# A change to a kernel

A Trainium2 kernel in Tile. Each change is traced through the code before it is run; then its result is given, and at the end why.

## The inputs

From the reference program:

~~~python
kernel_name = 'mk_conv_preact_d2_conv_nhwc32_825e79'
~~~

The reference program's inputs, by name, type and shape:

~~~text
x: float32 [16, 256, 32, 32]
L0_conv_pos_embedding: float32 [1, 1024, 256]
L0_conv_w_qkv: float32 [256, 384]
L0_conv_w_out: float32 [128, 256]
L0_conv_b_out: float32 [256]
L0_conv_w_ff1: float32 [256, 128]
L0_conv_b_ff1: float32 [128]
L0_conv_w_ff2: float32 [128, 256]
L0_conv_b_ff2: float32 [256]
L0_conv_g1: float32 [256]
L0_conv_beta1: float32 [256]
L0_conv_g2: float32 [256]
L0_conv_beta2: float32 [256]
L1_conv_rel_h: float32 [1, 256, 1, 32]
L1_conv_rel_w: float32 [1, 256, 32, 1]
L1_conv_gate_w: float32 [256, 256, 3]
L1_conv_gate_b: float32 [256]
L1_conv_in_proj_w: float32 [1024, 256]
L1_conv_conv_w: float32 [512, 1, 4]
L1_conv_conv_b: float32 [512]
L1_conv_x_proj_w: float32 [144, 512]
L1_conv_dt_proj_w: float32 [512, 16]
L1_conv_dt_proj_b: float32 [512]
L1_conv_A_log: float32 [512, 64]
L1_conv_D: float32 [512]
L1_conv_out_proj_w: float32 [256, 512]
~~~

## The kernel

This version passes the check below.

~~~python
from contextlib import ExitStack
from functools import partial
from itertools import chain, cycle
import concourse.bass as bass
import concourse.tile as tile
from concourse import mybir
from concourse._compat import with_exitstack
from concourse.bass import ds, ts
from concourse.masks import make_identity
F32 = mybir.dt.float32
BF16 = mybir.dt.bfloat16
AF = mybir.ActivationFunctionType
ALU = mybir.AluOpType
AX = mybir.AxisListType
PSUM = bass.MemoryType.PSUM
DRAM = bass.MemoryType.DRAM
P = 128
C = 256
KC = C // P
L = 1024
HL = 512
NG = 16
HEADS, DH = 4, 32
INNER = HEADS * DH
NJ = L // P
DI = 512
ND = DI // P
NS = 64
RANK = 16
CONV = 4
SLOTS = 8
UNITS = ND * 4 * 2 * SLOTS
_COLS = {}
_n = 0
for _name, _w in (
    ("b_out", KC), ("b_ff2", KC), ("g1", KC), ("beta1", KC), ("g2", KC), ("beta2", KC),
    ("b_ff1", 1), ("conv_b", ND), ("dt_b", ND), ("D", ND),
    ("conv_w", ND * CONV), ("rel_h", KC * 32), ("rel_w", KC * 32), ("A_log", ND * NS),
):
    _COLS[_name] = (_n, _w)
    _n += _w
NV = _n
@with_exitstack
def attention_then_scan_kernel(
    ctx: ExitStack,
    tc: tile.TileContext,
    x: bass.AP,
    pos: bass.AP,
    w_qk: bass.AP,
    w_v: bass.AP,
    w_out: bass.AP,
    w_ff1: bass.AP,
    w_ff2: bass.AP,
    w_gate: bass.AP,
    w_in: bass.AP,
    w_x: bass.AP,
    w_dt: bass.AP,
    w_o: bass.AP,
    gate_bias: bass.AP,
    vecs: bass.AP,
    out: bass.AP,
):
    nc = tc.nc
    B = x.shape[0]
    def pool(name, bufs, **kw):
        return ctx.enter_context(tc.tile_pool(name=name, bufs=bufs, **kw))
    const = pool("const", 1)
    wts = pool("wts", 1)
    wide = pool("wide", 10)
    half = pool("half", 4)
    ptp = pool("ptp", 4)
    small = pool("small", 2)
    dutp = pool("dutp", 7)
    blk = pool("blk", 2)
    hst = pool("hst", 1)
    dram = pool("dram", 2, space=DRAM)
    dram1 = pool("dram1", 1, space=DRAM)
    aps = pool("aps", 2, space=PSUM)
    yps = pool("yps", 1, space=PSUM)
    accp = pool("accp", 1, space=PSUM)
    mm = pool("mm", 2, space=PSUM)
    beside = {"scan": False}
    alone, spare = cycle((mm, aps)), []
    def bank(src, name):
        return src.tile([P, HL], F32, name=name, tag="mm" if src is mm else "av")
    def free_bank(name):
        if spare:
            return spare.pop()
        if next(alone) is mm:
            return bank(mm, name)
        both = aps.tile([P, L], F32, name=name, tag="a")
        spare.append(both[:, hs(1)])
        return both[:, hs(0)]
    tables = {}
    def table(name):
        if name == "log" and tables.get("now") != name:
            nc.scalar.preload_act_table_set("natural_log_exp_and_others")
        tables["now"] = name
    def psum(name, dims=P):
        return (bank(mm, name) if beside["scan"] else free_bank(name))[:dims]
    three = cycle((mm, mm, accp))
    def psum3(name):
        return bank(next(three), name) if beside["scan"] else free_bank(name)
    def work(name, n=L):
        return wide.tile([P, L + 2 + CONV], F32, name=name, tag="wide")[:, :n]
    def hwork(name):
        return half.tile([P, HL], F32, name=name, tag="half")
    def hs(h):
        return ts(h, HL)
    NC = NV - ND * NS
    vec = const.tile([P, NC], F32, name="vec")
    nc.sync.dma_start(vec, vecs[:, :NC])
    def col(name, i=0, n=1):
        o, w = _COLS[name]
        assert i + n <= w
        return vec[:, o + i : o + i + n]
    gate_b = const.tile([1, C], F32, name="gate_b")
    nc.sync.dma_start(gate_b, gate_bias)
    one_row = const.tile([1, P], F32, name="one_row")
    nc.vector.memset(one_row, 1.0)
    ident = const.tile([P, P], F32, name="ident")
    make_identity(nc, ident)
    avg = const.tile([P, P], F32, name="avg")
    nc.vector.memset(avg, 1.0 / C)
    eps = const.tile([P, 1], F32, name="eps")
    nc.vector.memset(eps, 1e-5)
    cwh = const.tile([P, ND * CONV], F32, name="cwh")
    nc.vector.tensor_scalar(cwh, col("conv_w", 0, ND * CONV), 0.5, None, ALU.mult)
    cbh = const.tile([P, ND], F32, name="cbh")
    nc.vector.tensor_scalar(cbh, col("conv_b", 0, ND), 0.5, None, ALU.mult)
    a_neg = work("a_neg", ND * NS)
    nc.sync.dma_start(a_neg, vecs[:, NC:])
    nc.scalar.activation(a_neg, a_neg, AF.Exp)
    nc.vector.tensor_scalar(a_neg, a_neg, -1.0, None, ALU.mult)
    acol = const.tile([P, DI // 2], F32, name="acol")
    a2 = work("a2", 2 * P).rearrange("p (j n i) -> p j n i", j=2, i=2)
    for k in range(ND):
        ps = psum("acol_ps")[:, :64].rearrange("p (q s) -> p q s", q=4)
        nc.vector.memset(a2, 0.0)
        for j in range(2):
            nc.vector.tensor_copy(a2[:, j, :, j], a_neg[:, ts(k, NS)])
        for j in range(2):
            nc.tensor.matmul(
                ps, a2[:, j].rearrange("p n i -> p (n i)"),
                ident.rearrange("p (q j s) -> p q j s", q=4, j=2)[:, :, j],
                start=(j == 0), stop=(j == 1),
            )
        nc.scalar.copy(acol[:, ts(k, 64)].rearrange("p (q s) -> p q s", q=4), ps)
    pick = const.tile([P, 8, NS, 2], BF16, name="pick")
    for e in range(2):
        some = ident[ds(64 * e, 48), ds(64 * e, 48)].rearrange("p (r j i) -> p r i j", r=3, j=2)
        one = work("one", 16).rearrange("p (i j) -> p i j", j=2)[ds(64 * e, 48)]
        nc.vector.tensor_tensor(one, some[:, 0], some[:, 1], ALU.add)
        nc.vector.tensor_tensor(one, one, some[:, 2], ALU.add)
        nc.vector.tensor_copy(
            pick[ds(64 * e, 48)], one.unsqueeze(2).to_broadcast([48, 8, NS, 2])
        )
    par = const.tile([P, 2], F32, name="par")
    for j in range(2):
        nc.vector.tensor_reduce(par[:, j : j + 1], ident[:, j:P:2], AX.X, ALU.add)
    turn = const.tile([P, 8, 2, 8], F32, name="turn")
    grid = ident.rearrange("p (m x j) -> p x j m", x=8, j=2)
    for c in range(8):
        nc.vector.tensor_copy(turn[:, c], grid[:, c])
    wxd = const.tile([P, ND, 32], F32, name="wxd")
    nc.gpsimd.memset(wxd, 0.0)
    wdt4 = const.tile([P, DI], F32, name="wdt4")
    nc.gpsimd.memset(wdt4, 0.0)
    for d in range(ND):
        nc.sync.dma_start(wxd[:, d, :RANK], w_x[ts(d, P), :RANK])
        nc.sync.dma_start(wdt4[ds(32 * d, RANK)], w_dt)
    ones = dram1.tile([1, L], F32, name="ones", tag="ones")
    t = work("ones_s")[:1]
    nc.vector.memset(t, 1.0)
    nc.sync.dma_start(ones, t)
    rel = dram1.tile([C, L], F32, name="rel", tag="rel")
    for k in range(KC):
        t = work("rel_s").rearrange("p (i j) -> p i j", j=32)
        rh = col("rel_h", 32 * k, 32).unsqueeze(1).to_broadcast([P, 32, 32])
        rw = col("rel_w", 32 * k, 32).unsqueeze(2).to_broadcast([P, 32, 32])
        nc.vector.tensor_copy(t, rh)
        nc.vector.tensor_tensor(t, t, rw, ALU.add)
        nc.sync.dma_start(rel[ts(k, P), :], t)
    yb = yps.tile([P, HL], F32, name="yb", tag="yb")
    nc.vector.memset(yb, 0.0)
    cd = hst.tile([P, L // 16, 64], F32, name="cd", tag="cd")
    nc.gpsimd.memset(cd, 0.0)
    def weights(*specs):
        w = wts.tile([P, 4160], F32, name="w", tag="w")
        at, views, fetches = 0, [], []
        for src, k in specs:
            n = src.shape[-1]
            if k == 0:
                v = w[: src.shape[0], at : at + n]
                at += n
            else:
                v = w[:, at : at + k * n].rearrange("p (k e) -> p k e", k=k)
                src = src.rearrange("(k p) e -> p k e", p=P)
                at += k * n
            views.append(v)
            fetches.append(partial(nc.sync.dma_start, v, src))
        return views, fetches
    def along(steps, fetches):
        for share in steps:
            go = fetches.pop(0) if fetches else None
            if go:
                go()
            yield share
        assert not fetches
    def grouped(ap):
        return ap.rearrange("p (h g t) -> p h g t", g=NG, t=2)
    def over_group(s):
        return s.unsqueeze(1).unsqueeze(3).to_broadcast([P, L // (2 * NG), NG, 2])
    def group_norm(src, dst):
        def sum_of(part, s, k):
            view = part.rearrange("p (h g t) -> p g h t", g=NG, t=2)
            nc.vector.tensor_reduce(s[:, k, :], view, AX.XY, ALU.add)
        def mean_of(s, name):
            m = psum(f"{name}_ps")[:, :NG]
            for k in range(KC):
                nc.tensor.matmul(m, avg, s[:, k, :], start=(k == 0), stop=(k == KC - 1))
            return m
        per = C / (C * L / NG)
        s = small.tile([P, KC, NG], F32, name="gn_s", tag="gn_s")
        sum_of(src[0], s, 0)
        yield 1
        sum_of(src[1], s, 1)
        m = mean_of(s, "gn_m")
        yield 1
        s = small.tile([P, KC, NG], F32, name="gn_q", tag="gn_s")
        qs = []
        nc.vector.tensor_scalar(m, m, per, None, ALU.mult)
        for k in range(KC):
            nc.vector.tensor_tensor(grouped(dst[k]), grouped(src[k]), over_group(m), ALU.subtract)
            q = work("gn_sq")
            nc.scalar.activation(q, dst[k], AF.Square)
            qs.append(q)
            yield 1
        sum_of(qs[0], s, 0)
        yield 1
        sum_of(qs[1], s, 1)
        del qs, q
        v = mean_of(s, "gn_v")
        yield 1
        table("log")
        nc.scalar.activation(v, v, AF.Ln, bias=eps, scale=per)
        nc.scalar.activation(v, v, AF.Exp, scale=-0.5)
        yield 2.2
        for k in range(KC):
            nc.vector.tensor_tensor(grouped(dst[k]), grouped(dst[k]), over_group(v), ALU.mult)
            yield 0.6
    def layer_norm(src, dst, g, b):
        def mean_of(parts, name):
            m = psum3(name)
            for k in range(KC):
                nc.tensor.matmul(m, avg, parts[k], start=(k == 0), stop=(k == KC - 1))
            return m
        def centre(h, m):
            qs = []
            for k in range(KC):
                d = dst[k][:, hs(h)]
                nc.vector.tensor_tensor(d, src[k][:, hs(h)], m, ALU.subtract)
                q = hwork("ln_sq")
                nc.scalar.activation(q, d, AF.Square)
                qs.append(q)
            return qs
        m0 = mean_of([t[:, hs(0)] for t in src], "ln_m")
        yield 1.3
        m1 = mean_of([t[:, hs(1)] for t in src], "ln_m")
        yield 1.3
        q0 = centre(0, m0)
        yield 1
        vs = [mean_of(q0, "ln_v")]
        q1 = centre(1, m1)
        yield 1.2
        vs.append(mean_of(q1, "ln_v"))
        yield 1.3
        for v in vs:
            table("log")
            nc.scalar.activation(v, v, AF.Ln, bias=eps)
        for v in vs:
            nc.scalar.activation(v, v, AF.Exp, scale=-0.5)
        yield 2.5
        for h in range(2):
            for k in range(KC):
                d = dst[k][:, hs(h)]
                nc.vector.tensor_tensor(d, d, vs[h], ALU.mult)
                nc.scalar.activation(d, d, AF.Identity, bias=col(b, k), scale=col(g, k))
            yield 1.2
    state = [dict() for _ in range(B)]
    def fetch(to, src, k):
        t = work("xs")
        nc.sync.dma_start(t, src[ts(k, P), :])
        to.append(t)
    def fetches(to, src, n=KC):
        return [partial(fetch, to, src, k) for k in range(n)]
    def first_norm(b, besides=()):
        xs, tok = [], []
        kept = state[b]["kept"] = dram.tile([C, L], F32, name="kept", tag="kept")
        if "x" in state[b]:
            xs = state[b].pop("x")
        else:
            for go in fetches(xs, x[b]):
                go()
            yield 0.4
        gn = [work("gn") for _ in range(KC)]
        yield from along(group_norm(xs, gn), fetches(tok, pos) + [None] * 3 + list(besides))
        for k in range(KC):
            nc.gpsimd.tensor_tensor(tok[k], tok[k], gn[k], ALU.add)
            nc.sync.dma_start(kept[ts(k, P), :], tok[k])
            yield 0.6
    def attention_layer(b):
        (wqk_s, wv_s, wout_s, wff1_s, wff2_s), bring = weights(
            (w_qk, KC), (w_v, KC), (w_out, 1), (w_ff1, KC), (w_ff2, 1)
        )
        def bring_qk():
            for k in range(KC):
                src = w_qk[ts(k, P), :].rearrange("p (h s e) -> s p h e", h=HEADS, s=2)
                for i in range(2):
                    to = wqk_s[:, k, ts(i, P)].rearrange("p (h e) -> p h e", h=HEADS)
                    nc.sync.dma_start(to, src[i])
        bring[0] = bring_qk
        kept = state[b]["kept"]
        if "tok" not in state[b]:
            for go in fetches(state[b].setdefault("tok", []), kept):
                go()
            yield 1
        tok = state[b].pop("tok")
        xn = [work("xn") for _ in range(KC)]
        yield from along(layer_norm(tok, xn, "g1", "beta1"), bring)
        q4, k4 = work("q4"), work("k4")
        qas, kas = [], []
        def spaced(to, src, pair):
            t = work("sp")
            for e in range(2):
                nc.sync.dma_start(t[ds(2 * DH * e, DH)], src[ts(2 * pair + e, DH)])
            to.append(t)
        for i, (t, scale) in enumerate(((q4, DH**-0.5), (k4, 1.0))):
            for hf in range(2):
                ps = psum("qk_ps")
                for k in range(KC):
                    nc.tensor.matmul(
                        ps, wqk_s[:, k, ts(i, P)], xn[k][:, hs(hf)], start=(k == 0), stop=(k == KC - 1)
                    )
                nc.scalar.activation(t[:, hs(hf)], ps, AF.Copy, scale=scale)
                yield 1.5
        mx = small.tile([P, 2 * 2 * NJ], F32, name="mx", tag="mx")
        kd = hwork("kd")
        nc.vector.tensor_tensor(kd, k4[:, hs(0)], k4[:, hs(1)], ALU.subtract)
        waiting = []
        def maxima():
            for s, r, at in waiting:
                nc.vector.tensor_tensor_reduce(
                    r, s, r, 1.0, -3.0e38, ALU.add, ALU.max, mx[:, at : at + 1]
                )
            waiting.clear()
        def against(pair, e):
            o = 2 * DH * e + DH
            nc.sync.dma_start(kas[pair][o : o + 1], ones)
        to_space = [
            partial(spaced, to, src, pair)
            for pair in range(HEADS // 2) for to, src in ((qas, q4), (kas, k4))
        ] + [partial(against, pair, e) for pair in range(HEADS // 2) for e in range(2)]
        for c in range(2 * NJ):
            for g in range(2):
                maxima()
                pair = []
                for keys in (kd, k4[:, hs(1)]):
                    s = psum3("s_ps")
                    for e in range(2):
                        r = ts(2 * g + e, DH)
                        nc.tensor.matmul(
                            s[ts(e, 64)], q4[r, ts(c, 64)], keys[r], start=True, stop=True
                        )
                    pair.append(s)
                over = ptp.tile([P, HL], F32, name="over", tag="pt")
                nc.scalar.activation(over, pair[0], AF.Relu)
                waiting.append((pair[1], over, g * 2 * NJ + c))
                if to_space:
                    to_space.pop(0)()
                yield 1
        maxima()
        del q4, k4, to_space, kd, pair, s, keys, over
        neg = small.tile([P, HEADS * NJ], F32, name="neg", tag="neg")
        nc.vector.tensor_scalar(neg, mx, -1.0, None, ALU.mult)
        ps = psum("neg_ps", HEADS * NJ)[:, :P]
        nc.tensor.matmul(ps, neg, ident, start=True, stop=True)
        yield 1
        negt = hwork("negt")[: HEADS * NJ, :P]
        nc.scalar.copy(negt, ps)
        for h in range(HEADS):
            pair, e = divmod(h, 2)
            o = 2 * DH * e + DH
            nc.sync.dma_start(qas[pair][o : o + 1], negt[ts(pair, 2 * NJ), ts(e, 64)])
        yield 1
        vv = []
        for g in range(2):
            t = work("vv").rearrange("p (j h e) -> p j h e", j=NJ // 2, h=HEADS)
            nc.vector.memset(t[:, :, :, DH:], 1.0)
            ps = psum("v_ps").rearrange("p (j e) -> p j e", j=NJ // 2)
            for j in range(NJ // 2):
                for k in range(KC):
                    nc.tensor.matmul(
                        ps[:, j, :], xn[k][:, ts(g * (NJ // 2) + j, P)], wv_s[:, k, :],
                        start=(k == 0), stop=(k == KC - 1),
                    )
            nc.scalar.copy(t[:, :, :, :DH], ps.rearrange("p j (h d) -> p j h d", h=HEADS))
            vv.append(t)
            yield 2.2
        ao = sums = None
        av = None
        def evacuate(pair, hf, e):
            h, o = 2 * pair + e, 2 * DH * e
            nc.scalar.copy(ao[ts(h, DH), hs(hf)], av[o : o + DH])
            nc.scalar.copy(sums[ts(h, DH), hs(hf)], av[o + DH : o + 2 * DH])
        for pair in range(HEADS // 2):
            qa, ka = qas[pair], kas[pair]
            if pair == 0:
                ao, sums = work("ao"), work("sums")
            for hf in range(2):
                pts = []
                def values(j):
                    for e in range(2):
                        nc.tensor.matmul(
                            av[ts(e, 2 * DH)],
                            vv[j // (NJ // 2)][:, j % (NJ // 2), 2 * pair + e, :], pts[e],
                            start=(j == 0), stop=(j == NJ - 1),
                        )
                    pts.clear()
                for j in range(NJ):
                    scores = []
                    for e in range(2):
                        r = ds(2 * DH * e, DH + 1)
                        s = psum("st_ps")
                        nc.tensor.matmul(s, ka[r, ts(j, P)], qa[r, hs(hf)], start=True, stop=True)
                        scores.append(s)
                    if j == 1:
                        av = accp.tile([P, HL], F32, name="av", tag="av")
                    if pts:
                        values(j - 1)
                    for s in scores:
                        pt = ptp.tile([P, HL], F32, name="pt", tag="pt")
                        nc.scalar.activation(pt, s, AF.Exp)
                        pts.append(pt)
                    if j == 0 and hf == 1:
                        evacuate(pair, 0, 1)
                    yield 1.75
                values(NJ - 1)
                evacuate(pair, hf, 0)
                yield 1
            evacuate(pair, 1, 1)
            yield 1
        den = dram.tile([2, HEADS, L], F32, name="den", tag="den")
        nc.sync.dma_start(den[0], sums[::DH, :])
        few = small.tile([P, HEADS * L // P], F32, name="few", tag="few")
        rows = [den[i].rearrange("h (p c) -> (h p) c", c=HEADS * L // P) for i in range(2)]
        yield 1
        nc.sync.dma_start(few, rows[0])
        yield 1
        tok = []
        for go in fetches(tok, kept):
            go()
            yield 0.5
        yield 0.5
        nc.vector.reciprocal(few, few)
        yield 1
        nc.sync.dma_start(rows[1], few)
        yield 1
        for h in range(HEADS):
            nc.sync.dma_start(sums[ts(h, DH)], den[1, h : h + 1].partition_broadcast(DH))
            if h % 2 == 1:
                yield 0.5
        yield 0.5
        yield 0.5
        outs = []
        for hf in range(2):
            nc.vector.tensor_tensor(ao[:, hs(hf)], ao[:, hs(hf)], sums[:, hs(hf)], ALU.mult)
            for k in range(KC):
                for i, ps in outs:
                    if i == k:
                        t = tok[k][:, hs(0)]
                        nc.vector.scalar_tensor_tensor(t, ps, col("b_out", k), t, ALU.add, ALU.add)
            outs.clear()
            for k in range(KC):
                ps = psum("o_ps")
                nc.tensor.matmul(ps, wout_s[:, 0, ts(k, P)], ao[:, hs(hf)], start=True, stop=True)
                outs.append((k, ps))
            yield 1.3
        for k, ps in outs:
            t = tok[k][:, hs(1)]
            nc.vector.scalar_tensor_tensor(t, ps, col("b_out", k), t, ALU.add, ALU.add)
        del outs, ps
        yield 1.2
        xs = []
        xn = [work("xn2") for _ in range(KC)]
        yield from along(layer_norm(tok, xn, "g2", "beta2"), fetches(xs, x[b]))
        hdn = work("hdn")
        f1 = []
        for hf in range(2):
            nc.vector.tensor_tensor(xs[hf], xs[hf], tok[hf], ALU.add)
            ps = psum("f1_ps")
            for k in range(KC):
                nc.tensor.matmul(
                    ps, wff1_s[:, k, :], xn[k][:, hs(hf)], start=(k == 0), stop=(k == KC - 1)
                )
            f1.append(ps)
            yield 1.1
        for hf in range(2):
            table("gelu")
            nc.scalar.activation(hdn[:, hs(hf)], f1[hf], AF.Gelu, bias=col("b_ff1"))
        yield 2
        outs = []
        for hf in range(3):
            for k, ps in enumerate(outs):
                t = xs[k][:, hs(hf - 1)]
                nc.vector.scalar_tensor_tensor(t, ps, col("b_ff2", k), t, ALU.add, ALU.add)
            outs = []
            for k in range(KC if hf < 2 else 0):
                ps = psum("f2_ps")
                nc.tensor.matmul(ps, wff2_s[:, 0, ts(k, P)], hdn[:, hs(hf)], start=True, stop=True)
                outs.append(ps)
            yield 1.2
        state[b]["xs"] = xs
        state[b]["xr"] = dram.tile([C, L], F32, name="xr", tag="xr")
    def scan_inputs(b):
        st = state[b]
        (win_s, wg_s, wx_s), bring = weights(
            (w_in, KC), (w_gate.rearrange("c t o -> c (t o)"), KC), (w_x, ND)
        )
        wg_s = wg_s.rearrange("p k (t o) -> p k t o", t=3)
        xs = st.pop("xs")
        xp = [work("xp", L + 2) for _ in range(KC)]
        body = [t[:, 1 : L + 1] for t in xp]
        for t in xp:
            nc.vector.memset(t[:, 0:1], 0.0)
            nc.vector.memset(t[:, L + 1 : L + 2], 0.0)
        rels = []
        yield from along(
            group_norm(xs, body),
            [partial(nc.sync.dma_start, st["xr"][ts(k, P), :], xs[k]) for k in range(KC)]
            + fetches(rels, rel) + bring,
        )
        del xs
        for k in range(KC):
            nc.vector.tensor_tensor(body[k], body[k], rels[k], ALU.add)
            yield 0.6
        del rels
        zs = dram.tile([DI, L], F32, name="zs", tag="zs")
        ready = []
        def finish_z(keep=0):
            while len(ready) > keep:
                d, hf, z, t, ps = ready.pop(0)
                nc.vector.scalar_tensor_tensor(z[:, hs(hf)], t, 1.0, ps, ALU.add, ALU.mult)
                if hf == 1:
                    nc.sync.dma_start(zs[ts(d, P), :], z)
        for d in range(ND):
            z = work("z")
            for hf in range(2):
                finish_z(1)
                ps = psum3("z_ps")
                for k in range(KC):
                    nc.tensor.matmul(
                        ps, win_s[:, k, ds(DI + d * P, P)], body[k][:, hs(hf)],
                        start=(k == 0), stop=(k == KC - 1),
                    )
                t = hwork("z_t")
                table("tanh")
                nc.scalar.activation(t, ps, AF.Tanh, scale=0.5)
                ready.append((d, hf, z, t, ps))
                yield 1.3
        del z, t, ps
        us, ups = [], []
        ud = dram.tile([DI, L], F32, name="ud", tag="ud")
        gs = dram.tile([C, L], F32, name="gs", tag="gs")
        def project(d, hf):
            if hf == 0:
                ups.append(work("up", L + CONV - 1))
                nc.vector.memset(ups[d][:, : CONV - 1], 0.0)
                us.append(work("u"))
            ps = psum("u_ps")
            for k in range(KC):
                nc.tensor.matmul(
                    ps, win_s[:, k, ts(d, P)], body[k][:, hs(hf)],
                    start=(k == 0), stop=(k == KC - 1),
                )
            last = d * CONV + CONV - 1
            nc.scalar.copy(ups[d][:, ds(CONV - 1 + hf * HL, HL)], ps)
            nc.scalar.activation(
                us[d][:, hs(hf)], ps, AF.Identity,
                bias=cbh[:, d : d + 1], scale=cwh[:, last : last + 1],
            )
        def tap(d, t):
            i = d * CONV + t
            u = us[d]
            nc.vector.scalar_tensor_tensor(
                u, ups[d][:, t : t + L], cwh[:, i : i + 1], u, ALU.mult, ALU.add
            )
        gates = {}
        def gate(o, hf, q, k):
            if (hf, q, k) == (0, 0, 0):
                gates["g"] = work("g")
            if (q, k) == (0, 0):
                gates["ps"] = psum("g_ps")
            g, ps = gates["g"], gates["ps"]
            first = o * HL + hf * 2 + q
            for t in range(3):
                nc.tensor.matmul(
                    ps[:, ts(q, C)], xp[k][:, ds(first + t, P, 4)], wg_s[:, k, t, :],
                    start=(k == 0 and t == 0), stop=False,
                )
            if k < KC - 1:
                return
            nc.tensor.matmul(ps[:, ts(q, C)], one_row, gate_b, start=False, stop=True)
            if q == 1:
                table("tanh")
                nc.scalar.activation(g[:, hs(hf)], ps, AF.Tanh, scale=0.5)
                if hf == 1:
                    nc.sync.dma_start(gs[ts(o, P), :], g)
        finish_z()
        project(0, 0)
        yield 1
        project(0, 1)
        yield 1
        for d in range(ND):
            for t in range(2):
                tap(d, t)
                if d + 1 < ND:
                    project(d + 1, t)
                yield 1
            tap(d, 2)
            table("tanh")
            nc.scalar.activation(ups[d][:, :L], us[d], AF.Tanh)
            gate(d // 2, d % 2, 0, 0)
            yield 1
            gate(d // 2, d % 2, 0, 1)
            yield 1.5
            nc.vector.scalar_tensor_tensor(us[d], ups[d][:, :L], 1.0, us[d], ALU.add, ALU.mult)
            ups[d] = None
            nc.sync.dma_start(ud[ts(d, P), :], us[d])
            gate(d // 2, d % 2, 1, 0)
            yield 1
            gate(d // 2, d % 2, 1, 1)
            yield 1.5
        gates.clear()
        del xp, body
        dt, bc = work("dt"), work("bc")
        for hf in range(2):
            ps = psum("r_ps")
            for d in range(ND):
                nc.tensor.matmul(
                    ps[ts(d, 32)], wxd[:, d], us[d][:, hs(hf)], start=True, stop=True
                )
            nc.scalar.copy(dt[:, hs(hf)], ps)
            yield 1
            ps = psum("x_ps")
            for d in range(ND):
                nc.tensor.matmul(
                    ps, wx_s[:, d, RANK:], us[d][:, hs(hf)], start=(d == 0), stop=(d == ND - 1)
                )
                if d == 1:
                    yield 1.5
            nc.scalar.copy(bc[:, hs(hf)], ps)
            yield 1.5
        rows = dram.tile([2 * NS, L], F32, name="rows", tag="rows")
        nc.sync.dma_start(rows, bc)
        dps = dram.tile([ND * 3 * P, L], BF16, name="dps", tag="dps")
        dus = dram.tile([DI, L], F32, name="dus", tag="dus")
        dpv = dps.rearrange("(k q e p x) t -> k p e q x t", k=ND, q=4, e=2, p=3)
        def begin(d, hf):
            ps = psum("d_ps")
            nc.tensor.matmul(ps, wdt4[:, ts(d, P)], dt[:, hs(hf)], start=True, stop=True)
            e = hwork("sp_e")
            nc.scalar.activation(e, ps, AF.Abs, bias=col("dt_b", d))
            nc.scalar.activation(e, e, AF.Exp, scale=-1.0)
            return ps, e
        def more(d, ps, e):
            s = hwork("sp_s")
            nc.scalar.activation(s, e, AF.Copy, bias=1.0)
            nc.scalar.activation(ps, ps, AF.Relu, bias=col("dt_b", d))
            return ps, e, s
        def rest(ps, e, s):
            nc.vector.scalar_tensor_tensor(ps, s, 1.0, ps, ALU.subtract, ALU.subtract)
            nc.vector.tensor_tensor(ps, ps, e, ALU.subtract)
        table("log")
        items = [begin(0, 0)]
        yield 1
        for d in range(ND):
            items = [more(d, *items[0]), begin(d, 1)]
            yield 1.3
            items[1] = more(d, *items[1])
            rest(*items[0])
            yield 1.1
            rest(*items[1])
            for ps, e, s in items:
                table("log")
                nc.scalar.activation(s, s, AF.Ln)
            yield 1.3
            pc = [ptp.tile([P, L], BF16, name="pc", tag="pt") for _ in range(3)]
            for hf, (ps, e, s) in enumerate(items):
                nc.vector.tensor_tensor(ps, s, ps, ALU.subtract)
                nc.scalar.copy(pc[0][:, hs(hf)], ps)
            yield 1.1
            du = work("du")
            for hf, (ps, e, s) in enumerate(items):
                nc.vector.tensor_tensor(du[:, hs(hf)], us[d][:, hs(hf)], ps, ALU.mult)
            nc.sync.dma_start(dus[ts(d, P), :], du)
            yield 1.1
            for hf, (ps, e, s) in enumerate(items):
                nc.vector.tensor_tensor(ps, ps, pc[0][:, hs(hf)], ALU.subtract)
                nc.scalar.copy(pc[1][:, hs(hf)], ps)
            yield 1.1
            for hf, (ps, e, s) in enumerate(items):
                nc.vector.tensor_tensor(pc[2][:, hs(hf)], ps, pc[1][:, hs(hf)], ALU.subtract)
            items, ps, e, s = [], None, None, None
            for p in range(3):
                for e in range(2):
                    nc.sync.dma_start(dpv[d, p, e], pc[p][e:P:2])
            if d + 1 < ND:
                items = [begin(d + 1, 0)]
            yield 1.1
        st.update(zs=zs, gs=gs, ud=ud, rows=rows, dps=dps, dus=dus)
        st["ys"] = dram.tile([DI, L], F32, name="ys", tag="ys")
        yield 1
    GATE = ([0.6, 0.6, 0.4] * ND)[:-1] + [1.3] * 8 + [1]
    def gate_loads(b):
        st = state[b]
        (wo_s,), bring = weights((w_o, ND))
        ys, us, zs, gs, xs = [], [], [], [], []
        come = [
            partial(fetch, to, st[name], d)
            for d in range(ND) for to, name in ((ys, "ys"), (us, "ud"), (zs, "zs"))
        ]
        come.insert(1, bring[0])
        come += [
            partial(fetch, to, st[name], k) for k in range(KC) for to, name in ((gs, "gs"), (xs, "xr"))
        ]
        st["gate"] = ys, us, zs, gs, xs, wo_s, come[4:]
        return come[:4]
    def gate_and_store(b):
        if "gate" not in state[b]:
            for go in gate_loads(b):
                go()
        ys, us, zs, gs, xs, wo_s, come = state[b].pop("gate")
        for d in range(ND):
            come.pop(0)()
            nc.vector.scalar_tensor_tensor(us[d], us[d], col("D", d), ys[d], ALU.mult, ALU.add)
            ys[d] = None
            yield 0.6
            come.pop(0)()
            nc.gpsimd.tensor_tensor(us[d], us[d], zs[d], ALU.mult)
            zs[d] = None
            yield 0.6
            if d + 1 < ND:
                come.pop(0)()
                yield 0.4
        if b + 2 < B:
            come += fetches(state[b + 2].setdefault("tok", []), state[b + 2]["kept"])
        ready = []
        def finish():
            for o, hf, ps in ready:
                nc.vector.scalar_tensor_tensor(ps, gs[o][:, hs(hf)], 1.0, ps, ALU.add, ALU.mult)
                t = xs[o][:, hs(hf)]
                nc.vector.scalar_tensor_tensor(t, ps, 0.25, t, ALU.mult, ALU.add)
                if hf == 1:
                    nc.sync.dma_start(out[b, ts(o, P), :], xs[o])
            ready.clear()
        for o in range(KC):
            for hf in range(2):
                ps = psum3("m_ps")
                for q in range(2):
                    first = o * HL + hf * 2 + q
                    for d in range(ND):
                        nc.tensor.matmul(
                            ps[:, ts(q, C)], us[d][:, ds(first, P, 4)], wo_s[:, d, :],
                            start=(d == 0), stop=(d == ND - 1),
                        )
                    if q == 1:
                        finish()
                    if come:
                        come.pop(0)()
                    yield 1.3
                ready.append((o, hf, ps))
        finish()
        del ps
        yield 1
        state[b].clear()
    units = [
        (b, k, q, e, i)
        for b in range(B) for k in range(ND) for q in range(4) for e in range(2) for i in range(SLOTS)
    ]
    blocks, loaded, decays = {}, {}, {}
    now = {}
    def load(n):
        b, k, q, e, i = units[n]
        st = state[b]
        if (k, q, e, i) == (0, 0, 0, 0):
            bt = hst.tile([P, L], F32, name="bt", tag="bt")
            ct = hst.tile([P, L], F32, name="ct", tag="ct")
            for v, lo in ((bt, 0), (ct, NS)):
                src = st["rows"][lo : lo + NS, :]
                nc.sync.dma_start(v, src.unsqueeze(1).to_broadcast([NS, 2, L]))
            blocks[b] = {"bt": bt, "ct": ct}
        if i == 0:
            pieces = blk.tile([P, HL], BF16, name="pieces", tag="pieces")
            rows = ds(((k * 4 + q) * 2 + e) * 48, 48)
            for hf in range(2):
                nc.sync.dma_start(pieces[ds(64 * hf, 48)], st["dps"][rows, hs(hf)])
            blocks[b, k, q, e] = pieces
        du = dutp.tile([P, L], F32, name="dub", tag="dub")
        src = st["dus"][ts(k, P)].rearrange("(q j i e) c -> q e i j c", q=4, j=2, i=SLOTS)[q, e, i]
        nc.sync.dma_start(du, src.unsqueeze(0).to_broadcast([NS, 2, L]))
        loaded[n] = du
    def inputs(n):
        v = loaded[n]
        nc.gpsimd.tensor_tensor(v, v, blocks[units[n][0]]["bt"], ALU.mult)
    def decay(n):
        b, k, q, e, i = units[n]
        pieces = blocks[b, k, q, e]
        a = decays[n] = aps.tile([P, L], F32, name="a", tag="a")
        for hf in (1, 0):
            r = ds(64 * hf, 48)
            w = pick[r, i].rearrange("p n j -> p (n j)")
            nc.tensor.matmul(a[:, hs(hf)], w, pieces[r], start=True, stop=True)
        at = 64 * k + 16 * q + 2 * i + e
        nc.scalar.activation(a, a, AF.Exp, scale=acol[:, at : at + 1])
    def scan(n):
        b, k, q, e, i = units[n]
        if i == 0:
            now["h", e] = hst.tile([P, SLOTS, L], F32, name=f"h{e}", tag=f"h{e}")
        nc.vector.tensor_tensor_scan(
            now["h", e][:, i, :], decays.pop(n), loaded.pop(n), 0.0, ALU.mult, ALU.add
        )
    def spread_c(b, c):
        ct = blocks[b]["ct"].rearrange("p (a c x) -> p a c x", c=2, x=8)
        for j in range(2):
            nc.scalar.activation(
                cd[:, :, 48 * c + j : 48 * c + j + 15 : 2], ct[:, :, c],
                AF.Identity, scale=par[:, j : j + 1],
            )
    def outputs(b, k, q, e):
        hbuf = now["h", e]
        y2 = hst.tile([P, 4, 256], F32, name="y2", tag="y2")
        for r in range(4):
            for s in range(4):
                for c in range(2):
                    for g in range(4):
                        at = 256 * r + 64 * s + 16 * g + 8 * c
                        nc.tensor.matmul(
                            yb[ts(g, 32), ts(s, 64)],
                            cd[:, at // 16, ts(c, 32)], hbuf[:, :, at : at + 8],
                            start=(c == 0), stop=(c == 1),
                        )
                if s == 3:
                    nc.scalar.copy(y2[:, r], yb[:, :256])
                if s % 2 == 1:
                    yield
        some = yb[:, 256:384].rearrange("p (j m x) -> p x j m", j=2, m=8)
        for x in range(8):
            for r in range(4):
                nc.tensor.matmul(
                    some[ts(r, 32), x], y2[:, r, x:256:8], turn[:, x], start=True, stop=True
                )
        yo = blk.tile([P, P], F32, name="yo", tag="yo")
        nc.scalar.copy(yo, yb[:, 256:384])
        for _ in range(3):
            yield
        to = state[b]["ys"][ds(k * P + 32 * q, 32)].rearrange(
            "(j i e) (a c) -> e j a i c", j=2, e=2, a=16
        )
        for j in range(2):
            nc.sync.dma_start(to[e, j], yo[:, ts(j, 64)])
    def prepare(b):
        return chain(first_norm(b), attention_layer(b), scan_inputs(b))
    steps = list(prepare(0))
    def gap(share, rate):
        return share if share < 1 else max(1.0, share / rate)
    def rate_for(shares, room):
        lo, hi = 0.01, 10.0
        for _ in range(40):
            mid = (lo + hi) / 2
            lo, hi = (mid, hi) if sum(gap(w, mid) for w in shares) > room else (lo, mid)
        return hi
    AHEAD, LEAD = 6, 4
    beside["scan"] = True
    spare.clear()
    for n in range(AHEAD):
        load(n)
    for n in range(LEAD):
        inputs(n)
    for n in range(2):
        decay(n)
    running = []
    side, rate, due = iter(()), 1.0, 0.0
    for n, (b, k, q, e, i) in enumerate(units):
        at = n % UNITS
        if at == 0:
            parts = [prepare(b + 1)] if b + 1 < B else []
            total = steps * len(parts)
            if b > 0:
                if b + 1 < B:
                    parts = [
                        first_norm(b + 1, gate_loads(b - 1)), gate_and_store(b - 1),
                        attention_layer(b + 1), scan_inputs(b + 1),
                    ]
                else:
                    parts = [gate_and_store(b - 1)]
                total = total + GATE
            side = chain(*parts)
            rate, due = rate_for(total, UNITS - AHEAD - 3), 0.0
        if at == UNITS - AHEAD:
            for _ in side:
                pass
            if b + 2 < B:
                for go in fetches(state[b + 2].setdefault("x", []), x[b + 2]):
                    go()
        if n + AHEAD < len(units):
            load(n + AHEAD)
        if n + LEAD < len(units):
            inputs(n + LEAD)
        if n % UNITS == SLOTS:
            spread_c(b, 1)
        if i == 0 and n > 0:
            running.insert(0, outputs(*units[n - 1][:4]))
        for g in list(running):
            if next(g, g) is g:
                running.remove(g)
        if n % UNITS == SLOTS - 1:
            spread_c(b, 0)
        scan(n)
        if n + 2 < len(units):
            decay(n + 2)
        if at >= (1 if b + 1 < B else 8):
            due -= 1.0
            while due <= 0.0:
                due += gap(next(side, 1e9), rate)
    for g in running:
        for _ in g:
            pass
    for _ in outputs(*units[-1][:4]):
        pass
    beside["scan"] = False
    for _ in gate_and_store(B - 1):
        pass
    last = {}
    order = mybir.DependencyInfo(mybir.DependencyClass.NoSync, mybir.DependencyReason.DATA)
    queues = (
        mybir.EngineType.PE, mybir.EngineType.Activation,
        mybir.EngineType.DVE, mybir.EngineType.Pool,
    )
    for ins in list(nc.cur_bb.bb.instructions):
        if ins.engine in queues:
            if ins.engine in last:
                tc.add_manual_dep(ins, last[ins.engine], order, reason="program order")
            last[ins.engine] = ins.name
def kernel(**inputs):
    import numpy as np
    import concourse.bacc as bacc
    from concourse.bass_utils import run_bass_kernel_spmd
    a0 = {k[8:]: np.asarray(v) for k, v in inputs.items() if k.startswith("L0_conv_")}
    a1 = {k[8:]: np.asarray(v) for k, v in inputs.items() if k.startswith("L1_conv_")}
    x = np.asarray(inputs["x"])
    B = x.shape[0]
    def by_part(v, k):
        return v.reshape(k, P, -1).transpose(1, 0, 2).reshape(P, -1)
    qkv = a0["w_qkv"].reshape(C, 3, HEADS, DH)
    parts = {
        "b_out": by_part(a0["b_out"], KC), "b_ff2": by_part(a0["b_ff2"], KC),
        "g1": by_part(a0["g1"], KC), "beta1": by_part(a0["beta1"], KC),
        "g2": by_part(a0["g2"], KC), "beta2": by_part(a0["beta2"], KC),
        "b_ff1": by_part(a0["b_ff1"], 1),
        "conv_b": by_part(a1["conv_b"], ND), "dt_b": by_part(a1["dt_proj_b"], ND),
        "D": by_part(a1["D"], ND), "conv_w": by_part(a1["conv_w"], ND),
        "rel_h": by_part(a1["rel_h"], KC), "rel_w": by_part(a1["rel_w"], KC),
        "A_log": by_part(a1["A_log"], ND),
    }
    arrays = {
        "x": x.reshape(B, C, L),
        "pos": a0["pos_embedding"][0].T,
        "w_qk": qkv[:, :2].transpose(0, 2, 1, 3).reshape(C, 2 * INNER),
        "w_v": qkv[:, 2].reshape(C, INNER),
        "w_out": a0["w_out"],
        "w_ff1": a0["w_ff1"],
        "w_ff2": a0["w_ff2"],
        "w_gate": a1["gate_w"].transpose(1, 2, 0),
        "w_in": a1["in_proj_w"].T,
        "w_x": a1["x_proj_w"].T,
        "w_dt": a1["dt_proj_w"].T,
        "w_o": a1["out_proj_w"].T,
        "gate_bias": a1["gate_b"][None],
        "vecs": np.concatenate([parts[n] for n in _COLS], axis=1),
    }
    arrays = {f"in_{k}_dram": np.ascontiguousarray(v) for k, v in arrays.items()}
    nc = bacc.Bacc("TRN2", target_bir_lowering=False, num_devices=1)
    args = [
        nc.dram_tensor(k, v.shape, mybir.dt.from_np(v.dtype), kind="ExternalInput").ap()
        for k, v in arrays.items()
    ]
    args.append(nc.dram_tensor("out_0_dram", (B, C, L), F32, kind="ExternalOutput").ap())
    with tile.TileContext(nc) as tc:
        attention_then_scan_kernel(tc, *args)
    r = run_bass_kernel_spmd(nc, [arrays], core_ids=[0])
    return r.results[0]["out_0_dram"].reshape(x.shape)
~~~

## The check

Each version is built for the chip and then run in the instruction-level simulator with its race detector on. The run must end, and the outputs must be finite and agree with the reference within bounds. A version can fail by a data race, a semaphore race, a deadlock, NaN or inf, wrong values, a read of memory that it has not written, or a refusal by the build. The simulator fills memory that was never written with NaN and refuses most reads of bytes that still belong to an earlier tile. Tile gives a tile its slot at its first write; tiles of one tag take their slots in the order in which the code first writes them, while other ready work may be reordered; a deadlock over slots is found when the kernel is built. The race detector takes semaphore waits and drains, with what follows from them, as order. Queue order serves between TensorE's matmuls and transposes, except in the row-tile case below; on another engine it does not order a compute instruction's write after an earlier compute instruction's read, whatever the distance. It also counts as data races, when nothing orders them, two engines on one PSUM bank and 32-partition quadrant, reads included; two matmuls from different row tiles of one tiling mode into one bank and quadrant; and two Pool instructions in which different Q7 cores both read or both write the same 16 partitions, the cores being counted from each operand's start partition. A wait on an engine's compute instruction covers its earlier compute instructions. Most reads of SBUF or PSUM bytes last written under another tensor's name are refused, padding included.

## Change 1, to the kernel above

~~~diff
--- before.py
+++ after.py
@@ -70,7 +70,7 @@
     half = pool("half", 4)
     ptp = pool("ptp", 4)
     small = pool("small", 2)
-    dutp = pool("dutp", 7)
+    dutp = pool("dutp", 8)
     blk = pool("blk", 2)
     hst = pool("hst", 1)
     dram = pool("dram", 2, space=DRAM)
@@ -158,9 +158,9 @@
     par = const.tile([P, 2], F32, name="par")
     for j in range(2):
         nc.vector.tensor_reduce(par[:, j : j + 1], ident[:, j:P:2], AX.X, ALU.add)
-    turn = const.tile([P, 8, 2, 8], F32, name="turn")
-    grid = ident.rearrange("p (m x j) -> p x j m", x=8, j=2)
-    for c in range(8):
+    turn = const.tile([P, 16, 2, 4], F32, name="turn")
+    grid = ident.rearrange("p (m x j) -> p x j m", x=16, j=2)
+    for c in range(16):
         nc.vector.tensor_copy(turn[:, c], grid[:, c])
     wxd = const.tile([P, ND, 32], F32, name="wxd")
     nc.gpsimd.memset(wxd, 0.0)
@@ -794,8 +794,8 @@
         b, k, q, e, i = units[n]
         st = state[b]
         if (k, q, e, i) == (0, 0, 0, 0):
-            bt = hst.tile([P, L], F32, name="bt", tag="bt")
-            ct = hst.tile([P, L], F32, name="ct", tag="ct")
+            bt = dutp.tile([P, L], F32, name="bt", tag="dub")
+            ct = dutp.tile([P, L], F32, name="ct", tag="dub")
             for v, lo in ((bt, 0), (ct, NS)):
                 src = st["rows"][lo : lo + NS, :]
                 nc.sync.dma_start(v, src.unsqueeze(1).to_broadcast([NS, 2, L]))
@@ -831,34 +831,34 @@
             now["h", e][:, i, :], decays.pop(n), loaded.pop(n), 0.0, ALU.mult, ALU.add
         )
     def spread_c(b, c):
-        ct = blocks[b]["ct"].rearrange("p (a c x) -> p a c x", c=2, x=8)
+        ct = blocks[b]["ct"].rearrange("p (a c x) -> p a c x", c=2, x=16)
+        to = cd.rearrange("p (a c) w -> p a c w", c=2)
         for j in range(2):
             nc.scalar.activation(
-                cd[:, :, 48 * c + j : 48 * c + j + 15 : 2], ct[:, :, c],
+                to[:, :, c, 32 * c + j : 32 * c + j + 31 : 2], ct[:, :, c],
                 AF.Identity, scale=par[:, j : j + 1],
             )
     def outputs(b, k, q, e):
         hbuf = now["h", e]
-        y2 = hst.tile([P, 4, 256], F32, name="y2", tag="y2")
-        for r in range(4):
-            for s in range(4):
+        y2 = hst.tile([P, 8, 256], F32, name="y2", tag="y2")
+        for u in range(8):
+            for s in range(2):
                 for c in range(2):
-                    for g in range(4):
-                        at = 256 * r + 64 * s + 16 * g + 8 * c
+                    for g in range(2):
+                        at = 128 * u + 64 * s + 32 * g + 16 * c
                         nc.tensor.matmul(
-                            yb[ts(g, 32), ts(s, 64)],
-                            cd[:, at // 16, ts(c, 32)], hbuf[:, :, at : at + 8],
+                            yb[ts(g, 64), ts(s, 128)],
+                            cd[:, at // 16], hbuf[:, :, at : at + 16],
                             start=(c == 0), stop=(c == 1),
                         )
-                if s == 3:
-                    nc.scalar.copy(y2[:, r], yb[:, :256])
-                if s % 2 == 1:
-                    yield
-        some = yb[:, 256:384].rearrange("p (j m x) -> p x j m", j=2, m=8)
-        for x in range(8):
-            for r in range(4):
+            nc.scalar.copy(y2[:, u], yb[:, :256])
+            yield
+        some = yb[:, 256:384].rearrange("p (j m x) -> p x j m", j=2, m=4)
+        sums = y2.rearrange("p (h u) w -> p h (u w)", h=2)
+        for x in range(16):
+            for h in range(2):
                 nc.tensor.matmul(
-                    some[ts(r, 32), x], y2[:, r, x:256:8], turn[:, x], start=True, stop=True
+                    some[ts(h, 64), x], sums[:, h, x:1024:16], turn[:, x], start=True, stop=True
                 )
         yo = blk.tile([P, P], F32, name="yo", tag="yo")
         nc.scalar.copy(yo, yb[:, 256:384])
~~~

### Trace

1. Hunks in order.
- `dutp` goes from 7 to 8 bufs; tag "dub", tiles [128, 1024] F32, 4 KiB per partition each.
- `turn` becomes [P, 16, 2, 4], filled by 16 copies from `ident`; still 128 F32 per partition.
- `bt` and `ct` move from `hst` (tags "bt", "ct", one slot each) to `dutp`, tag "dub".
- `spread_c` writes `cd` in blocks of 16 columns of time, through a view `to`.
- `outputs`: `y2` grows to [P, 8, 256]; matmuls write `yb` in 64-partition, 128-column pieces; the turning matmuls use the new `turn`; `yo` and the store are unchanged.

2. SBUF space, bytes per partition. The change removes two 4096-byte slots from `hst`, adds one 4096-byte slot to `dutp`, and grows `y2` from 4096 to 8192. The sum is -8192 + 4096 + 4096 = 0, so the total equals the old one. PSUM tiles are unchanged.

3. Lifetime of `bt` and `ct` under tag "dub". Both are written in `load(n)` at the first unit of a batch, before that unit's `du`. `bt` is read by `inputs(n)`, `nc.gpsimd.tensor_tensor(v, v, blocks[units[n][0]]["bt"], ALU.mult)`, for every unit of the batch, n = 0 to 255 (UNITS = 4·4·2·8 = 256). The last of these, `inputs(255)`, is written at trip 251. `ct` is read only by `spread_c(b, 0)` at trip 7 and `spread_c(b, 1)` at trip 8. A `du` is freed after its `scan`.

4. Slot count in the prologue and first trips. `for n in range(AHEAD): load(n)` makes `bt`, `ct`, `du0` to `du5`: 8 tiles, 8 slots, all taken. Trip 0 writes `load(6)` first, then `inputs(4)`, then `scan(0)`. `du6` is the ninth tile and needs a slot. Question: can the release it needs happen? `du0` is released by `scan(0)` on VectorE, which needs `du0`, `inputs(0)` and `decay(0)`, all earlier. The closing loop chains program order only on PE, Activation, DVE and Pool; `nc.sync` DMAs are not chained. So the `du6` DMA waits for `scan(0)`, and `scan(0)` does not wait for `du6`. Slots come from a free pool, so `bt` holding its slot does not block the ninth tile.

5. Could a sync DMA held behind `du6` block `scan(0)`? The `pieces` DMAs for units 0 to 7 were written in `load(0)`. `load(8)` at trip 2 writes `pieces` for unit 8, first needed by `decay(8)` at trip 6. `du7` takes the slot of `du1` after `scan(1)`, `du8` that of `du2`. With `bt` and `ct` live, six `du` slots remain: `du(n+6)` waits for `scan(n)` and is first needed by `inputs(n+6)` at trip n+2. Each wait points backwards. After trip 8 `ct` is free, seven slots serve `du`, as before.

6. Batch boundary: B > 1, since the inputs printed give B = 16. At trip 250, `load(256)` makes a new `bt`, `ct`, `du256`. Live then: old `bt`, `du250` to `du255` = 7 slots, 1 free. New `bt` takes it. New `ct` waits for `scan(250)`, `du256` for `scan(251)` or the old `bt`. `scan(250)` needs `inputs(250)` (trip 246) and `decay(250)` (trip 248), both earlier. Old `bt` goes after `inputs(255)` at trip 251, on Pool, needing only `du255`, already placed. Trip 251 asks for `du257`: free after `scan(250)`, `scan(251)` and old `bt` are three slots for `ct`, `du256`, `du257`. `inputs(256)` at trip 252 needs `du256`; satisfied by trip 251's releases. `du258` (trip 252) takes `scan(252)`'s slot. The side work is drained before `load(256)`, and the `x` fetches use tag "wide". The `yo` stores on sync may queue behind a waiting load: `scan(250)` and `scan(251)` need `decay`, Activation instructions of earlier trips; the `yo` copy of the group begun at trip 240 comes at its ninth step, trip 248, and its stores at trip 251, after `load(257)`; `scan(251)` does not depend on those stores. No cycle forms.

7. `spread_c` layout. `cd` is [P, 64, 64]; `to` is [P, 32, 2, 64]. For c = 0 columns j, j+2, … j+30 (slice j : j+31 : 2, 16 elements); for c = 1, 32+j … 62+j, end bound 64 at most. Input `ct[:, :, c]` is [P, 32, 16]: time 32a+16c+x goes to block 2a+c, column 32c+2x+j, scaled by the parity `par[:, j]`. The other half of each block keeps the zero from `nc.gpsimd.memset(cd, 0.0)`.

8. First matmuls. `at // 16` = 8u+4s+2g+c, whose parity is c, matching step 7. lhsT [128, 64], rhs `hbuf[:, :, at:at+16]` [128, 8, 16], output [64, 128]. Output partition 64g+32c+2x+j, column 128s+16i+x'; useful where x = x'. Accumulation: for fixed s, c = 0 starts g = 0 (quadrants 0, 1) and g = 1 (quadrants 2, 3), then c = 1 adds. The Trainium skill, PSUM — Partial Sum Buffer, states that a start clears bits, not data, over the bank and written quadrants; s = 0 is complete before s = 1 starts, so its data stays. Last trip u=7, s=1, g=1, c=1: at = 1008, end 1024.

9. Timing of `cd` per batch. `spread_c(b, 0)` at trip 7 and `spread_c(b, 1)` at trip 8 precede the first `outputs` of b. The previous batch's last `outputs` starts at trip 0 and issues u = 7 at trip 7, before `spread_c(b, 0)` in that trip; all `cd` reads end there. `hbuf` reads also finish in 8 steps, before `h{e}` is rewritten 8 trips later. The turning step of the old generator runs at trip 8 after the new one's u = 0: the new one makes `y2` in the one-slot tag first. Order: `running.insert(0, ...)` puts the new generator first, so the new `y2[:, 0]` copy on Activation is written before the old generator's reads of old `y2` on PE.

10. Is step 9 a cycle or new? Count the old code: yields at s = 1, 3 for r = 0..3, 8 yields; its first step of a new generator ran r = 0, s = 0, 1 and no copy, so the new `y2` was first written on the second step, after the old turning matmuls. Now the copy `nc.scalar.copy(y2[:, u], yb[:, :256])` comes on the first step. At trip 16: new u = 0 matmuls, new copy into new `y2` (needs the slot), then the old turning matmuls read old `y2`, then `nc.scalar.copy(yo, ...)`. The slot frees after the old turning matmuls on PE. Those write `yb[:, 256:384]`, the same tile and bank as the copy's source `yb[:, :256]`; Tile serializes same-bank accesses of two engines within a tensor in code order, so the turning matmuls wait for the copy, which waits for the slot they release. `hst` has bufs 1. The cycle closes at trip 16, whatever B is.

11. Turning matmuls. `sums[:, h, x:1024:16]` gives 64 columns (u, s, i); `turn[:, x]` picks partition 32m+2x+j, m = 2g+c; output column 64j+16m+x, time 64(a)+16m+x with a = 8h+2u'+s; partition 64h+16u'+8s+i = 8a+i, matching `to[e, j]` as [16, 8, 64]. The values would be right.

12. Weighing. Space is even, "dub" slots resolve, indexing agrees. The one-slot `y2` wait at trip 16 is circular through the `yb` bank order on every schedule, and should be found at build. Forecast: deadlock.

Verdict before the run: it deadlocks (chance of passing: 7 in 100).

### Result

The version deadlocked.

~~~text
DeadlockException: Deadlock detected!
Tile w_5750 (needed by I-5882, InstDMACopy from kernel.py::207) is waiting for a slot of tag 'w' (without tag= or offset=, a tile's tag is its name) of pool 'wts' (bufs=1); all of that tag's slots are held by w_1701.
Tile pieces_2077 (needed by I-2078, InstDMACopy from kernel.py::807) is waiting for a slot of tag 'pieces' (without tag= or offset=, a tile's tag is its name) of pool 'blk' (bufs=2); all of that tag's slots are held by pieces_1659, pieces_1878.
Tile y2_1797 (needed by I-1806, InstTensorCopy from kernel.py::854) is waiting for a slot of tag 'y2' (without tag= or offset=, a tile's tag is its name) of pool 'hst' (bufs=1); all of that tag's slots are held by y2_1625.
Tile dub_1902 (needed by I-1903, InstDMACopy from kernel.py::811) is waiting for a slot of tag 'dub' (without tag= or offset=, a tile's tag is its name) of pool 'dutp' (bufs=8); all of that tag's slots are held by bt_1487, dub_1706, dub_1732, dub_1749, dub_1770, dub_1794, dub_1857, dub_1881.
If the tiles on a line above must be live at the same time, raise bufs= for their tag or give some of them another tag.
  line 999, in kernel: with tile.TileContext(nc) as tc:
~~~

## Trying a fix

Step 10 found this fault. `y2_1797`, needed by copy I-1806 at trip 16, waits for `y2_1625`, which the older generator's turning matmuls still have to read. `dub_1902` is the load of unit 25, held behind `scan(18)`; the `pieces_2077` and `w_5750` lines follow from the same stall.

~~~diff
--- before.py
+++ after.py
@@ -921,5 +921,5 @@
             spread_c(b, 1)
         if i == 0 and n > 0:
-            running.insert(0, outputs(*units[n - 1][:4]))
+            running.append(outputs(*units[n - 1][:4]))
         for g in list(running):
             if next(g, g) is g:
~~~

Appending makes the older generator take its ninth step first, so the last reads of old `y2` precede the new `y2[:, 0]` copy in code and one slot is enough. Every step keeps its trip, so the `cd`, `hbuf`, `yo` and `ys` timing stays, and space is unchanged. The remaining risk is a fault at the batch boundary, where new `bt` and `ct` share the eight `dub` slots; counted through, those waits resolve. Chance of passing: 88 in 100.

The patched version passed the check.

The run confirms the order: with `running.append`, the old turning matmuls come before the new `y2[:, 0]` copy, and one slot suffices. The patch cures the fault for the check and keeps the whole change; the patched version was not run on a chip. It gives up the new group's first matmuls being queued ahead of the old group's turning matmuls and `yo` copy. Another place to mend, not run here, is the yield of u = 0: moved from after its `y2` copy to before it, it keeps eight yields, and the new copy then comes a trip after the old turning matmuls. A yield added there would not do, because it also puts off the turning matmuls by one step.

## Why change 1 failed

The message reports `y2_1797` waiting for the slot that `y2_1625` holds. A tile keeps its slot until its last use, and `hst = pool("hst", 1)` gives the tag a single slot. Before the change the same `running.insert(0, ...)` was harmless: the yield at `s % 2 == 1` came before the copy at `s == 3`, so a new generator's first step wrote no `y2`.

The bank order is a chip need. The Trainium skill, PSUM — Partial Sum Buffer, states that two engines that access one bank and quadrant at the same time collide, even at disjoint columns.

On a chip. The build stops while the instructions are being ordered, so no program exists and nothing reaches a chip.

The trace in hindsight. Step 10 decided it, building on the order found in step 9.

The same-bank edge in step 10 is not named in the message, but the code shows no other path from the copy to the old turning matmuls.

Step 6 took B = 16 from the inputs, and the message agrees. `w_1701` was made between `y2_1625` and `y2_1797`, during the scan of the first batch, where only the preparation of a next batch fetches weights. So B exceeds 1, and the passing run went through the batch boundary.

The `dub` holders are `bt_1487` and seven `dub` tiles, with no `ct`, as step 5 counted. The patched version keeps `bt` and `ct` under `dub` and keeps the new indexing, and it passed, so neither made the fault.

To carry over. When yields move in interleaved generators that share a one-slot tag, check that no reader of the old tile waits, directly or through other instructions, for the new tile's first write. Include orderings that arise only from sharing a PSUM bank. Tracing the old tile's last reader before the new tile's first write, as the patch does, is a simple way to avoid such a wait.
